# A change to a kernel

A Trainium2 kernel in raw Bass for eight cores. Each change is traced through the code before it is run; then its result is given, and at the end why.

## The inputs

From the reference program:

~~~python
kernel_name = 'mk_seq_postln_d1_jaxref_1024_6d8f92'
def setup_inputs(seed: int = 0):
    np.random.seed(seed)
    _w = jnp.asarray
    def _L0_attn_setup():
        import jax, jax.numpy as jnp
        import numpy as np
        import math
        B, S, DM, H = (4, 4096, 1024, 16)
        HD = DM // H
        key = jax.random.key(seed)
        ks = jax.random.split(key, 5)
        def xavier(k, shape):
            bound = math.sqrt(6.0 / (shape[0] + shape[1]))
            return jax.random.uniform(k, shape, jnp.float32, -bound, bound)
        return {'x': jax.random.normal(ks[0], (B, S, DM), jnp.float32), 'Wq': xavier(ks[1], (DM, DM)), 'Wk': xavier(ks[2], (DM, DM)), 'Wv': xavier(ks[3], (DM, DM)), 'Wfc': xavier(ks[4], (DM, DM))}
    _L0_attn_in = _L0_attn_setup()
    def _L0_ffn_setup():
        import jax, jax.numpy as jnp
        import numpy as np
        B, S, DIM = (4, 4096, 1024)
        BASE_COUPLING = 0.1
        NUM_CYCLES = 3
        def _gelu(x):
            return jax.nn.gelu(x, approximate=False)
        def _coupling_net(h, w1, b1, w2, b2, w3, b3, w4, b4):
            h = _gelu(h @ w1 + b1)
            h = _gelu(h @ w2 + b2)
            h = _gelu(h @ w3 + b3)
            return jax.nn.sigmoid(h @ w4 + b4)
        def _global_net(h, w1, b1, w2, b2, w3, b3):
            h = _gelu(h @ w1 + b1)
            h = _gelu(h @ w2 + b2)
            return jax.nn.sigmoid(h @ w3 + b3)
        def _twist(x):
            o_r, o_i, p_r, p_i = jnp.split(x, 4, axis=-1)
            return jnp.concatenate([p_r, -p_i, -o_r, o_i], axis=-1)
        key = jax.random.key(seed)
        ks = jax.random.split(key, 9)
        d = DIM
        def w(k, fan_in, fan_out):
            return jax.random.normal(k, (fan_in, fan_out), dtype=jnp.float32) / np.sqrt(fan_in).astype(np.float32)
        inp = {'x': jax.random.normal(ks[0], (B, S, d), dtype=jnp.float32)}
        cn_dims = [(d, d), (d, d // 2), (d // 2, d // 4), (d // 4, 1)]
        for i, (a, b) in enumerate(cn_dims):
            inp[f'cn_w{i + 1}'] = w(ks[1 + i], a, b)
            inp[f'cn_b{i + 1}'] = jnp.zeros((b,), dtype=jnp.float32)
        gc_dims = [(d, d // 2), (d // 2, d // 4), (d // 4, 1)]
        for i, (a, b) in enumerate(gc_dims):
            inp[f'gc_w{i + 1}'] = w(ks[5 + i], a, b)
            inp[f'gc_b{i + 1}'] = jnp.zeros((b,), dtype=jnp.float32)
        inp['adaptive_range'] = jnp.full((1,), 0.2, dtype=jnp.float32)
        return inp
    _L0_ffn_in = _L0_ffn_setup()
    _d = {
        "L0_attn_x": _L0_attn_in["x"],
        "L0_attn_Wq": _L0_attn_in["Wq"],
        "L0_attn_Wk": _L0_attn_in["Wk"],
        "L0_attn_Wv": _L0_attn_in["Wv"],
        "L0_attn_Wfc": _L0_attn_in["Wfc"],
        "L0_ffn_cn_w1": _L0_ffn_in["cn_w1"],
        "L0_ffn_cn_b1": _L0_ffn_in["cn_b1"],
        "L0_ffn_cn_w2": _L0_ffn_in["cn_w2"],
        "L0_ffn_cn_b2": _L0_ffn_in["cn_b2"],
        "L0_ffn_cn_w3": _L0_ffn_in["cn_w3"],
        "L0_ffn_cn_b3": _L0_ffn_in["cn_b3"],
        "L0_ffn_cn_w4": _L0_ffn_in["cn_w4"],
        "L0_ffn_cn_b4": _L0_ffn_in["cn_b4"],
        "L0_ffn_gc_w1": _L0_ffn_in["gc_w1"],
        "L0_ffn_gc_b1": _L0_ffn_in["gc_b1"],
        "L0_ffn_gc_w2": _L0_ffn_in["gc_w2"],
        "L0_ffn_gc_b2": _L0_ffn_in["gc_b2"],
        "L0_ffn_gc_w3": _L0_ffn_in["gc_w3"],
        "L0_ffn_gc_b3": _L0_ffn_in["gc_b3"],
        "L0_ffn_adaptive_range": _L0_ffn_in["adaptive_range"],
    }
    _x0 = _d["L0_attn_x"]
    _d["L0_attn_x"] = jax.random.normal(jax.random.fold_in(jax.random.key(seed), 1), (16, 2048, 1024), dtype=_x0.dtype)
    del _x0
    return _d
~~~

## The kernel

This version passes the check below. Parts that the changes do not touch are left out, as marked.

~~~python
import numpy as np
from contextlib import ExitStack
import concourse.bass as bass
import concourse.mybir as mybir
from concourse.bass_utils import run_bass_kernel_spmd
F32 = mybir.dt.float32
BF16 = mybir.dt.bfloat16
AF = mybir.ActivationFunctionType
ALU = mybir.AluOpType
AX = mybir.AxisListType
NCORES = 8
NTOK = 4096
D = 1024
NB = 8
NU = 128
NT = 32
LN_EPS = 1e-5
NEG = -1.0e30
LAG_S = 18
LAG_T = 19
LAG_FC = 23
LAG_X = 25
NSLOT = 151
QKV_ORD = {0: 0, 1: 1, 2: 2, 4: 3, 5: 4, 6: 5, 8: 6, 9: 7, 10: 8, 12: 9, 13: 10, 14: 11}
F_FIRST = {0: 2, 1: 1, 2: 1}
DENSE = []
SLOT_D = [[] for _ in range(NSLOT)]
IDX = {}
def add_dense(kind, a, c, slot=None):
    IDX[(kind, a, c)] = len(DENSE)
    if slot is not None:
        SLOT_D[slot].append(len(DENSE))
    DENSE.append((kind, a, c))
# ... lines 34 to 52 left out
N_ATT_DENSE = IDX[("Y", 1, 0)]
EVN, ADDN, BANK, PREV = [], [], [], []
# ... lines 55 to 62 left out
def build_nc():
    nc = bass.Bass("TRN2", target_bir_lowering=False)
    es = ExitStack()
    def din(name, shape):
        return nc.dram_tensor(name, shape, F32, kind="ExternalInput")
# ... lines 68 to 81 left out
    dout = nc.dram_tensor("out", [NTOK, D], F32, kind="ExternalOutput")
    sD_ = nc.dram_tensor("s_scr", [NT, 128, D], F32, kind="Internal")
    x1D = nc.dram_tensor("x1_scr", [NT, 128, D], BF16, kind="Internal")
    gD = nc.dram_tensor("g_scr", [NB, 1536], F32, kind="Internal")
    vD = nc.dram_tensor("v_scr", [2, 512, D], BF16, kind="Internal")
    BASE = (nc.sbuf_base + 63) // 64 * 64
    def at(name, cols, dtype, o):
        t = nc.alloc_sbuf_tensor_at(name, [128, cols], dtype, offset=BASE + o)
        assert BASE + o + cols * mybir.dt.size(dtype) <= nc.sbuf_top, name
        return t
# ... lines 92 to 98 left out
    QX = at("QX", 8192, BF16, 98304)
    KX = at("KX", 8192, BF16, 114688)
# ... lines 101 to 104 left out
    PT = [at("PT%d" % i, 512, BF16, 177408 + 1024 * i) for i in range(2)]
# ... lines 106 to 123 left out
    coef = [at("coef%d" % i, 20, F32, 29824 + 128 * i) for i in range(2)]
    ctmp = at("ctmp", 128, F32, 30080)
    yY = [at("Y0", 4096, F32, 147712), at("Y1", 4096, F32, 98304)]
    zZ = [at("Z0", 4096, F32, 81920), at("Z1", 4096, F32, 114688)]
    h1 = [at("h1%d" % i, 4096, BF16, 131072 + 8192 * i) for i in range(2)]
    h2 = at("h2", 2048, BF16, 164096)
    h3 = at("h3", 1024, BF16, 168192)
    th = at("th", 512, F32, 170240)
    tmp = [at("tmp%d" % i, 512, F32, 172288 + 2048 * i) for i in range(4)]
    tmv = [at("tmv%d" % i, 512, F32, o) for i, o in enumerate((205056, 207104, 30720))]
    G = [at("G%d" % i, 1536, F32, 49152 + 6144 * i) for i in range(2)]
    al2 = at("al2", 512, F32, 61440)
    be2 = at("be2", 512, F32, 63488)
    sL = [at("sL%d" % i, 1024, F32, 180480 + 4096 * i) for i in range(3)]
    oT = [at("oT%d" % i, 1024, F32, 192768 + 4096 * i) for i in range(3)]
    co = [209152]
    def col(name, cols, dtype):
        t = at(name, cols, dtype, co[0])
        co[0] += (cols * mybir.dt.size(dtype) + 31) // 32 * 32
        return t
    pk = col("pk_sb", 24, F32)
    st = col("st", NT * 12, F32)
# ... lines 146 to 156 left out
    def bank(name):
        return es.enter_context(nc.psum_tensor(name, [128, 512], F32))
    S = [bank("S0"), bank("S1")]
    TB = bank("T")
    AVB = bank("AV")
    XB = bank("X")
    DB = [bank("D0"), bank("D1"), bank("D2")]
# ... lines 164 to 167 left out
    def sem(name):
        return es.enter_context(nc.semaphore(name))
    def sems(name, k):
        return [sem(name + str(i)) for i in range(k)]
    sDN, sS, sT, sAV, sX, sL2, sL3, sL4, sGP = (
        sem(n) for n in ("sDN", "sS", "sT", "sAV", "sX", "sL2", "sL3", "sL4", "sGP"))
    sEXP, sEV, sPT, sAVe, sXe, sHA, sHB, sH2, sH3, sTH, sFA, sGA = (
        sem(n) for n in ("sEXP", "sEV", "sPT", "sAVe", "sXe", "sHA", "sHB", "sH2", "sH3",
                         "sTH", "sFA", "sGA"))
    sNM, sRC, sNORM, sAVo, sADD, sBN, sAG, sXB, sRED, sG, sM, sV, sA, sFN, sCO, sWN, sGC, sAB = (
        sem(n) for n in ("sNM", "sRC", "sNORM", "sAVo", "sADD", "sBN", "sAG", "sXB", "sRED",
                         "sG", "sM", "sV", "sA", "sFN", "sCO", "sWN", "sGC", "sAB"))
    sRS, sCF, sPAD = sem("sRS"), sem("sCF"), sem("sPAD")
    dXT, dWA, dQK, dVs, dVl = sems("dXT", 2), sems("dWA", 4), sems("dQK", 2), sems("dVs", 2), sems("dVl", 2)
    dXR, dSst, dX1, dX1L = sems("dXR", 2), sems("dSst", 2), sems("dX1", 2), sems("dX1L", 2)
    dSL, dO = sems("dSL", 3), sems("dO", 3)
    dMK, dID, dPK, dW1, dW2, dG, dGs = (sem(n) for n in ("dMK", "dID", "dPK", "dW1", "dW2", "dG", "dGs"))
    B1C, B2C, B3C, GB1, GB2 = 0, 8, 12, 15, 19
    def tensor_program(te):
        def scores(u):
            b, uu = divmod(u, 16)
# ... lines 189 to 201 left out
        def transposes(u):
            te.wait_ge(sNORM, u + 1)
            if u == 0:
                te.wait_ge(dID, 16)
            else:
                te.wait_ge(sPT, u)
            for g in range(4):
                mm = te.transpose(TBh[:, g * 128:(g + 1) * 128],
                                  Pn[u % 2][:, g * 128:(g + 1) * 128], ident[:, :])
            mm.then_inc(sT, 1)
        def weighted_sum(u):
# ... lines 213 to 218 left out
            if u >= 1:
                te.wait_ge(sAVe, u)
                te.wait_ge(sAVo, u)
            for g in range(4):
                mm = te.matmul(AVB[:, g * 128:(g + 1) * 128],
# ... lines 224 to 227 left out
        def x1_transposes(j):
            te.wait_ge(sXB, j + 1)
            if j >= 1:
                te.wait_ge(sXe, j)
            for k in range(8):
                mm = te.transpose(XBh[:, k * 128:(k + 1) * 128],
                                  x1b[j % 2][:, k * 128:(k + 1) * 128], ident[:, :])
            mm.then_inc(sX, 1)
        def dense(i):
            kind, a, c = DENSE[i]
            if PREV[i] is not None:
                te.wait_ge(sEV, EVN[PREV[i]])
                if ADDN[PREV[i]]:
                    te.wait_ge(sADD, ADDN[PREV[i]])
            if c == 0:
                if kind == "V":
                    te.wait_ge(dXT[a % 2], 16 * (a // 2 + 1))
                if kind in "VQK" and a == 0:
                    te.wait_ge(dWA["VQK".index(kind)], 16)
                if kind == "FC":
                    if a == 0:
                        te.wait_ge(dWA[3], 16)
                    te.wait_ge(sAVe, 4 * a + 4)
                    te.wait_ge(sAVo, 4 * a + 4)
                if kind == "Y":
                    te.wait_ge(dX1L[a % 2], 64 * (a // 2 + 1))
                    if a == 0:
                        te.wait_ge(dW1, 16)
                if kind == "Z" and a == 0:
                    te.wait_ge(sWN, 1)
            out = DB[BANK[i]][:, :]
            for k in range(8):
                if kind == "V":
                    l = xT[a % 2][:, k * 512 + (c // 2) * 128: k * 512 + (c // 2) * 128 + 128]
                    r = wv[:, k * 1024 + (c % 2) * 512: k * 1024 + (c % 2) * 512 + 512]
                elif kind == "FC":
                    l = attT[:, (a % 4) * 1024 + k * 128: (a % 4) * 1024 + k * 128 + 128]
                    r = wfc[:, k * 1024 + c * 512: k * 1024 + c * 512 + 512]
                else:
                    if kind == "Z" and k < 4:
                        l = w1n[:, k * 1024 + c * 128: k * 1024 + c * 128 + 128]
                    else:
                        w = {"Q": wq, "K": wk, "Y": w1, "Z": w1}[kind]
                        kk = k - 4 if kind == "Z" else k
                        l = w[:, kk * 1024 + c * 128: kk * 1024 + c * 128 + 128]
                    r = xT[a % 2][:, k * 512:(k + 1) * 512]
                mm = te.matmul(out, l, r, start=(k == 0), stop=(k == 7))
            mm.then_inc(sDN, 1)
        def layer2(q, ks):
            n, c = divmod(q, 3)
            if ks[0] == 0:
                if q == 0:
                    te.wait_ge(sEXP, NU)
                    te.wait_ge(sPT, NU)
                    te.wait_ge(sAVe, NU)
                    te.wait_ge(sAVo, NU)
                    te.wait_ge(dW2, 96)
                else:
                    te.wait_ge(sH2, 4 * q)
            if q == 1:
                te.wait_ge(sGA, 3)
            for k in ks:
                if c == 0:
                    te.wait_ge(sHA, 8 * n + k + 1)
                else:
                    te.wait_ge(sHB, 16 * n + 8 * (c - 1) + k + 1)
                for m in range(4):
                    mm = te.matmul(L2B[m][:, :], w2[:, k * 512 + m * 128: k * 512 + m * 128 + 128],
                                   h1[q % 2][:, k * 512:(k + 1) * 512],
                                   start=(k == 0), stop=(k == 7))
            if ks[-1] == 7:
                mm.then_inc(sL2, 1)
        def layer3(q):
            if q == 0:
                te.wait_ge(sXe, NT)
                te.wait_ge(sEV, EVN[N_ATT_DENSE - 1])
                te.wait_ge(sADD, 2 * NT)
            else:
                te.wait_ge(sTH, q)
            for k in range(4):
                te.wait_ge(sH2, 4 * q + k + 1)
                for m in range(2):
                    mm = te.matmul(L3B[m][:, :], w3[:, k * 256 + m * 128: k * 256 + m * 128 + 128],
                                   h2[:, k * 512:(k + 1) * 512], start=(k == 0), stop=(k == 3))
            mm.then_inc(sL3, 1)
        def layer4(q):
            te.wait_ge(sH3, 2 * q + 2)
            for k in range(2):
                mm = te.matmul(XB[:, :], w4[:, k * 128:(k + 1) * 128], h3[:, k * 512:(k + 1) * 512],
                               start=(k == 0), stop=(k == 1))
            mm.then_inc(sL4, 1)
        def global1():
            te.wait_ge(sGC, 1)
            te.wait_ge(sH2, 4)
            for m in range(4):
                for k in range(8):
                    mm = te.matmul(S[0][:, m * 2: m * 2 + 2], gw1[:, k * 512 + m * 128: k * 512 + m * 128 + 128],
                                   gc[:, k * 2: k * 2 + 2], start=(k == 0), stop=(k == 7))
            mm.then_inc(sGP, 1)
        def global2():
            te.wait_ge(sGA, 1)
            for m in range(2):
                for k in range(4):
                    mm = te.matmul(S[1][:, m * 2: m * 2 + 2], gw2[:, k * 256 + m * 128: k * 256 + m * 128 + 128],
                                   gh1[:, k * 2: k * 2 + 2], start=(k == 0), stop=(k == 3))
            mm.then_inc(sGP, 1)
        def global3():
            te.wait_ge(sGA, 2)
            for k in range(2):
                mm = te.matmul(TB[:, 0:2], gw3[:, k * 128:(k + 1) * 128], gh2[:, k * 2: k * 2 + 2],
                               start=(k == 0), stop=(k == 1))
            mm.then_inc(sGP, 1)
        for t in range(NSLOT):
# ... lines 341 to 352 left out
            if t == NSLOT - 3:
                dense(N_ATT_DENSE)
                layer2(0, range(8))
            if t >= LAG_X and (t - LAG_X) % 4 == 0 and (t - LAG_X) // 4 < NT:
                x1_transposes((t - LAG_X) // 4)
        for n in range(NB):
            q = 3 * n
            f = [IDX[("YZ"[i // 8], n + 1, i % 8)] for i in range(16)] if n + 1 < NB else []
            if n > 0:
                layer2(q, range(8))
                for i in f[0:1]:
                    dense(i)
                layer3(q)
                for i in f[1:2]:
                    dense(i)
                layer4(q)
                for i in f[2:4]:
                    dense(i)
                f = f[4:]
            else:
                dense(f[1])
                layer3(q)
                dense(f[2])
                global1()
                dense(f[3])
                global2()
                layer4(q)
                global3()
                dense(f[4])
                dense(f[5])
                f = f[6:]
            layer2(q + 1, range(0, 4))
            for i in f[0:1]:
                dense(i)
            layer2(q + 1, range(4, 8))
            for i in f[1:2]:
                dense(i)
            layer3(q + 1)
            for i in f[2:3]:
                dense(i)
            layer4(q + 1)
            gap = 4 if n > 0 else 2
            for i in f[3:3 + gap]:
                dense(i)
            f = f[3 + gap:]
            for j in range(4):
                layer2(q + 2, range(2 * j, 2 * j + 2))
                for i in f[j:j + 1]:
                    dense(i)
            for i in f[4:5]:
                dense(i)
            layer3(q + 2)
            layer4(q + 2)
    def scalar_program(a):
        def exps(u):
            a.wait_ge(sNM, u + 1)
            if u >= 3:
                a.wait_ge(sNORM, u - 2)
            for g in range(4):
                j = (u % 3) * 4 + g
                ins = a.activation(Pe[u % 3][:, g * 128:(g + 1) * 128], S[u % 2][:, g * 128:(g + 1) * 128],
                                   AF.Exp, bias=nm[:, j:j + 1], scale=1.0, accum_out=ls[:, j:j + 1])
            ins.then_inc(sEXP, 1)
        def evict(i):
            kind, b, c = DENSE[i]
            src = DB[BANK[i]][:, :]
            a.wait_ge(sDN, i + 1)
            if kind == "V":
                v = 4 * b + c // 2
                if v >= 2:
                    a.wait_ge(dVs[v % 2], 16 * (v // 2))
                a.activation(Vs[v % 2][:, (c % 2) * 512: (c % 2) * 512 + 512], src, AF.Copy).then_inc(sEV, 1)
            elif kind == "Q":
                if c == 0 and b >= 1:
                    a.wait_ge(dQK[1], 64 * b)
                a.activation(Qs[:, c * 512:(c + 1) * 512], src, AF.Copy, scale=0.125).then_inc(sEV, 1)
            elif kind == "K":
                a.activation(Ks[:, c * 512:(c + 1) * 512], src, AF.Copy).then_inc(sEV, 1)
            else:
                if b == 0 and kind == "Z":
                    a.wait_ge(dQK[1], 64 * NB)
                if b == 1:
                    a.wait_ge(sS, NU)
                if b >= 2:
                    a.wait_ge(sA, 16 * (b - 1))
                dst = (yY if kind == "Y" else zZ)[b % 2]
                a.activation(dst[:, c * 512:(c + 1) * 512], src, AF.Copy).then_inc(sEV, 1)
        def evict_pt(u):
            a.wait_ge(sT, u + 1)
            if u >= 2:
                a.wait_ge(sAV, u - 1)
            a.activation(PT[u % 2][:, :], TBh[:, 0:512], AF.Copy).then_inc(sPT, 1)
        def evict_even(u):
            j = u // 4
            a.wait_ge(sAV, u + 1)
            if u % 4 == 0 and j >= 4:
                a.wait_ge(sDN, IDX[("FC", j - 4, 1)] + 1)
            a.activation(bass.AP(attT, (j % 4) * 1024 + (u % 4) * 32, [[4096, 64], [8, 4], [128, 8], [1, 8]]),
                         bass.AP(AVB, 0, [[512, 64], [128, 4], [16, 8], [1, 8]]), AF.Copy).then_inc(sAVe, 1)
        def evict_x1(j):
            a.wait_ge(sX, j + 1)
            if j >= 2:
                a.wait_ge(sRED, j - 1)
                a.wait_ge(dX1[j % 2], 16 * (j // 2))
            a.activation(x1T[j % 2][:, :], XBh[:, :], AF.Copy).then_inc(sXe, 1)
        def gelu_first(n, k):
            q = 3 * n
            a.wait_ge(sEV, EVN[IDX[("Y", n, k)]])
            if q >= 2:
                a.wait_ge(sL2, q - 1)
            else:
                a.wait_ge(sAV, NU)
            a.activation(h1[q % 2][:, k * 512:(k + 1) * 512], yY[n % 2][:, k * 512:(k + 1) * 512],
                         AF.Gelu, bias=pk[:, B1C + k:B1C + k + 1]).then_inc(sHA, 1)
        def gelu_next(q, k):
            n, c = divmod(q, 3)
            u = 16 * n + 8 * (c - 1) + k
            a.wait_ge(sA, u + 1)
            if q >= 2:
                a.wait_ge(sL2, q - 1)
            a.activation(h1[q % 2][:, k * 512:(k + 1) * 512], tmp[k % 4][:, :],
                         AF.Gelu, bias=pk[:, B1C + k:B1C + k + 1]).then_inc(sHB, 1)
        def gelu2(q):
            a.wait_ge(sL2, q + 1)
            if q >= 1:
                a.wait_ge(sL3, q)
            for m in range(4):
                a.activation(h2[:, m * 512:(m + 1) * 512], L2B[m][:, :], AF.Gelu,
                             bias=pk[:, B2C + m:B2C + m + 1]).then_inc(sH2, 1)
        def gelu3(q):
            a.wait_ge(sL3, q + 1)
            if q >= 1:
                a.wait_ge(sL4, q)
            for m in range(2):
                a.activation(h3[:, m * 512:(m + 1) * 512], L3B[m][:, :], AF.Gelu,
                             bias=pk[:, B3C + m:B3C + m + 1]).then_inc(sH3, 1)
        def tanh(q):
            a.wait_ge(sL4, q + 1)
            if q >= 1:
                a.wait_ge(sG, q)
            if q == 0:
                a.wait_ge(sCO, 1)
            a.activation(th[:, :], XB[:, :], AF.Tanh, bias=cc[:, 0:1], scale=0.5).then_inc(sTH, 1)
        def final_a(j):
            n, i = divmod(j, 4)
            cf = coef[n % 2]
            a.wait_ge(sCF, n + 1)
            a.wait_ge(dSL[j % 3], 16 * (j // 3 + 1))
            if j >= 3:
                a.wait_ge(dO[j % 3], 32 * (j // 3))
            a.activation(oT[j % 3][:, 0:512], sL[j % 3][:, 0:512], AF.Identity,
                         bias=cf[:, 12 + i:13 + i], scale=cf[:, i:i + 1])
            a.activation(oT[j % 3][:, 512:1024], sL[j % 3][:, 512:1024], AF.Identity,
                         bias=cf[:, 16 + i:17 + i], scale=cf[:, i:i + 1]).then_inc(sFA, 1)
        def gelu_global(out, src, w, colbase):
            for m in range(w):
                ins = a.activation(out[:, m * 2:m * 2 + 2], src[:, m * 2:m * 2 + 2], AF.Gelu,
                                   bias=pk[:, colbase + m:colbase + m + 1])
            ins.then_inc(sGA, 1)
        for t in range(NSLOT):
# ... lines 513 to 527 left out
                    gelu_first(0, k)
            if t == NSLOT - 3:
                evict(N_ATT_DENSE)
            if t >= LAG_X and (t - LAG_X) % 4 == 0 and (t - LAG_X) // 4 < NT:
                evict_x1((t - LAG_X) // 4)
        for n in range(NB):
            q = 3 * n
            f = [IDX[("YZ"[i // 8], n + 1, i % 8)] for i in range(16)] if n + 1 < NB else []
            prev = [4 * (n - 1) + i for i in range(4)] if n > 0 else []
            gelu2(q)
            if n > 0:
                for i in f[0:1]:
                    evict(i)
                gelu3(q)
                for i in f[1:2]:
                    evict(i)
                tanh(q)
                for i in f[2:3]:
                    evict(i)
                gelu_next(q + 1, 0)
                for i in f[3:4]:
                    evict(i)
                f = f[4:]
            else:
                evict(f[1])
                gelu3(q)
                evict(f[2])
                a.wait_ge(sGP, 1)
                gelu_global(gh1, S[0], 4, GB1)
                evict(f[3])
                a.wait_ge(sGP, 2)
                gelu_global(gh2, S[1], 2, GB2)
                tanh(q)
                a.wait_ge(sGP, 3)
                a.activation(gth[:, :], TB[:, 0:2], AF.Tanh, bias=cc[:, 1:2], scale=0.5).then_inc(sGA, 1)
                evict(f[4])
                gelu_next(q + 1, 0)
                evict(f[5])
                f = f[6:]
            for k in range(1, 6):
                gelu_next(q + 1, k)
            for i in f[0:1]:
                evict(i)
            gelu_next(q + 1, 6)
            gelu_next(q + 1, 7)
            gelu2(q + 1)
            for j in prev[0:1]:
                final_a(j)
            for i in f[1:2]:
                evict(i)
            gelu3(q + 1)
            for i in f[2:3]:
                evict(i)
            tanh(q + 1)
            gap = 4 if n > 0 else 2
            g, f = f[3:3 + gap], f[3 + gap:]
            for j in prev[1:2]:
                final_a(j)
            for i in g[0:1]:
                evict(i)
            for j in prev[2:3]:
                final_a(j)
            for i in g[1:-1]:
                evict(i)
            gelu_next(q + 2, 0)
            gelu_next(q + 2, 1)
            if gap > 1:
                for i in g[-1:]:
                    evict(i)
            for k in range(2, 8):
                if n + 1 < NB and k % 2 == 0:
                    gelu_first(n + 1, k // 2 - 1)
                gelu_next(q + 2, k)
                if k % 2 == 1:
                    for i in f[k // 2 - 1: k // 2]:
                        evict(i)
            for i in f[3:4]:
                evict(i)
            gelu2(q + 2)
            for i in f[4:5]:
                evict(i)
            for j in prev[3:4]:
                final_a(j)
            gelu3(q + 2)
            tanh(q + 2)
            if n + 1 < NB:
                for k in range(3, 8):
                    gelu_first(n + 1, k)
        for i in range(4):
            final_a(4 * (NB - 1) + i)
    def vector_program(v):
        def negmax(u):
            v.wait_ge(sS, u + 1)
            if u >= 3:
                v.wait_ge(sEXP, u - 2)
            j = (u % 3) * 4
            v.tensor_reduce(nm[:, j:j + 4], S[u % 2][:, :].rearrange("p (g t) -> p g t", g=4),
                            AX.X, ALU.max, negate=True).then_inc(sNM, 1)
        def normalise(u):
            j = (u % 3) * 4
            v.wait_ge(sEXP, u + 1)
            v.reciprocal(rl[:, j:j + 4], ls[:, j:j + 4]).then_inc(sRC, 1)
            v.wait_ge(sRC, u + 1)
            if u >= 2:
                v.wait_ge(sT, u - 1)
            v.tensor_tensor(Pn[u % 2][:, :].rearrange("p (g t) -> p g t", g=4),
                            Pe[u % 3][:, :].rearrange("p (g t) -> p g t", g=4),
                            bass.AP(rl, j, [[12, 128], [1, 4], [0, 128]]), ALU.mult).then_inc(sNORM, 1)
        def evict_odd(u):
            j = u // 4
            v.wait_ge(sAVe, u + 1)
            if u % 4 == 0 and j >= 4:
                v.wait_ge(sDN, IDX[("FC", j - 4, 1)] + 1)
            v.tensor_copy(bass.AP(attT, 64 * 4096 + (j % 4) * 1024 + (u % 4) * 32,
                                  [[4096, 64], [8, 4], [128, 8], [1, 8]]),
                          bass.AP(AVB, 8, [[512, 64], [128, 4], [16, 8], [1, 8]])).then_inc(sAVo, 1)
        def residual(i):
            _, j, h = DENSE[i]
            v.wait_ge(sDN, i + 1)
            if h == 0:
                v.wait_ge(dXR[j % 2], 16 * (j // 2 + 1))
                if j >= 2:
                    v.wait_ge(dSst[j % 2], 16 * (j // 2))
            v.tensor_tensor(sT_[j % 2][:, h * 512:(h + 1) * 512], DB[BANK[i]][:, :],
                            xr[j % 2][:, h * 512:(h + 1) * 512], ALU.add).then_inc(sADD, 1)
        def statistics(j):
            for h in range(2):
                v.wait_ge(sADD, 2 * j + 1 + h)
                v.bn_stats(st[:, j * 12 + h * 6: j * 12 + h * 6 + 6],
                           sT_[j % 2][:, h * 512:(h + 1) * 512]).then_inc(sBN, 1)
            v.wait_ge(sBN, 2 * j + 2)
            v.bn_aggr(ag[:, j * 2:j * 2 + 2], st[:, j * 12:j * 12 + 12]).then_inc(sAG, 1)
        def x1_bf(j):
            v.wait_ge(sRS, j + 1)
            if j >= 2:
                v.wait_ge(sX, j - 1)
            v.tensor_scalar(x1b[j % 2][:, :], sT_[j % 2][:, :], ag[:, j * 2:j * 2 + 1], rs[:, j:j + 1],
                            ALU.subtract, ALU.mult).then_inc(sXB, 1)
        def token_sum(j):
            v.wait_ge(sXe, j + 1)
            v.tensor_reduce(red[:, j * 8:j * 8 + 8], x1T[j % 2][:, :].rearrange("p (k t) -> p k t", k=8),
                            AX.X, ALU.add).then_inc(sRED, 1)
        def coupling(q):
            n, c = divmod(q, 3)
            v.wait_ge(sTH, q + 1)
            if n >= 2 and c == 0:
                v.wait_ge(dGs, 16 * (n - 1))
            v.tensor_scalar(G[n % 2][:, c * 512:(c + 1) * 512], th[:, :], cc[:, 3:4],
                            cc[:, 4 + n // 4:5 + n // 4], ALU.mult, ALU.add).then_inc(sG, 1)
        def cycle_two(n):
            g1 = G[n % 2][:, 0:512]
            y, z = yY[n % 2], zZ[n % 2]
            u0 = 16 * n
            v.wait_ge(sG, 3 * n + 1)
            v.wait_ge(sEV, EVN[IDX[("Z", n, 7)]])
            for k in range(9):
                if k < 8:
                    if u0 + k >= 4:
                        v.wait_ge(sHB, u0 + k - 3)
                    v.tensor_tensor(tmp[k % 4][:, :], z[:, k * 512:(k + 1) * 512], g1, ALU.mult).then_inc(sM, 1)
                if k >= 1:
                    v.wait_ge(sM, 16 * n + k)
                    v.tensor_tensor(tmp[(k - 1) % 4][:, :], tmp[(k - 1) % 4][:, :],
                                    y[:, (k - 1) * 512:k * 512], ALU.add).then_inc(sA, 1)
        def cycle_three(n):
            g1, g2 = G[n % 2][:, 0:512], G[n % 2][:, 512:1024]
            y, z = yY[n % 2], zZ[n % 2]
            u0 = 16 * n + 8
            v.wait_ge(sG, 3 * n + 2)
            v.scalar_tensor_tensor(al2[:, :], g1, -1.0, g2, ALU.mult, ALU.mult).then_inc(sAB, 1)
            v.tensor_tensor(be2[:, :], g1, g2, ALU.add).then_inc(sAB, 1)
            v.wait_ge(sAB, 3 * n + 1)
            v.tensor_scalar(al2[:, :], al2[:, :], 1.0, None, ALU.add).then_inc(sAB, 1)
            for k in range(9):
                if k < 8:
                    v.wait_ge(sHB, u0 + k - 3)
                    if k == 0:
                        v.wait_ge(sAB, 3 * n + 2)
                    if k >= 3:
                        v.wait_ge(sA, u0 + k - 2)
                    elif n >= 1:
                        v.wait_ge(sA, 16 * n)
                    v.tensor_tensor(tmv[k % 3][:, :], z[:, k * 512:(k + 1) * 512], be2[:, :],
                                    ALU.mult).then_inc(sV, 1)
                    if k == 0:
                        v.wait_ge(sAB, 3 * n + 3)
                    v.tensor_tensor(tmp[k % 4][:, :], y[:, k * 512:(k + 1) * 512], al2[:, :],
                                    ALU.mult).then_inc(sM, 1)
                if k >= 1:
                    v.wait_ge(sM, 16 * n + 8 + k)
                    v.wait_ge(sV, 8 * n + k)
                    v.tensor_tensor(tmp[(k - 1) % 4][:, :], tmp[(k - 1) % 4][:, :],
                                    tmv[(k - 1) % 3][:, :], ALU.add).then_inc(sA, 1)
        def final_v(j):
            n, i = divmod(j, 4)
            cf = coef[n % 2]
            v.wait_ge(sFA, j + 1)
            o, s = oT[j % 3], sL[j % 3]
            v.scalar_tensor_tensor(o[:, 0:512], s[:, 512:1024], cf[:, 4 + i:5 + i], o[:, 0:512],
                                   ALU.mult, ALU.add)
            v.scalar_tensor_tensor(o[:, 512:1024], s[:, 0:512], cf[:, 8 + i:9 + i], o[:, 512:1024],
                                   ALU.mult, ALU.add).then_inc(sFN, 1)
        v.wait_ge(dPK, 16)
        v.tensor_scalar(cc[:, 0:1], pk[:, 14:15], 0.5, None, ALU.mult)
        v.tensor_scalar(cc[:, 1:2], pk[:, 21:22], 0.5, None, ALU.mult)
        v.tensor_scalar(cc[:, 2:3], pk[:, 22:23], 0.7, None, ALU.mult)
        v.tensor_scalar(cc[:, 3:4], pk[:, 22:23], 0.3, None, ALU.mult).then_inc(sCO, 1)
        for t in range(NSLOT):
            u, ut = t - LAG_S, t - LAG_T
# ... lines 737 to 755 left out
            if t == 126:
                v.wait_ge(dW1, 16)
                v.wait_ge(sDN, IDX[("Q", NB - 1, 7)] + 1)
                v.tensor_scalar(w1n[:, :], w1[:, 4096:8192], -1.0, None, ALU.mult).then_inc(sWN, 1)
        v.wait_ge(sRED, NT)
        v.tensor_reduce(gsum[:, :], bass.AP(red, 0, [[NT * 8, 128], [128, 2], [1, 8], [8, 16]]),
                        AX.X, ALU.add).then_inc(sRED, 1)
        v.wait_ge(sRED, NT + 1)
        v.tensor_scalar(bass.AP(gc, 0, [[16, 128], [1, 2], [2, 8]]),
                        bass.AP(gsum, 0, [[16, 128], [8, 2], [1, 8]]),
                        1.0 / 2048.0, None, ALU.mult).then_inc(sGC, 1)
        v.wait_ge(sGA, 3)
        v.wait_ge(sCO, 1)
        v.tensor_scalar(cc[:, 4:6], gth[:, :], cc[:, 2:3], 0.1, ALU.mult, ALU.add).then_inc(sCO, 1)
        v.wait_ge(sCO, 2)
        for n in range(NB):
            prev = [4 * (n - 1) + i for i in range(4)] if n > 0 else []
            coupling(3 * n)
            cycle_two(n)
            for j in prev[0:1]:
                final_v(j)
            coupling(3 * n + 1)
            cycle_three(n)
            for j in prev[1:4]:
                final_v(j)
            coupling(3 * n + 2)
        for i in range(4):
            final_v(4 * (NB - 1) + i)
    def gpsimd_program(g):
        def load_x(b):
            if b >= 2:
                g.wait_ge(sDN, IDX[("K", b - 2, 7)] + 1)
            g.dma_start(xT[b % 2][:, :], dxT.ap()[b]).then_inc(dXT[b % 2], 16)
        def rstd(j):
            g.wait_ge(sAG, j + 1)
            g.tensor_scalar(vt[:, 0:1], ag[:, j * 2 + 1:j * 2 + 2], LN_EPS, None, ALU.add)
            g.drain()
            g.tensor_tensor(rs[:, j:j + 1], vt[:, 0:1], mhalf[:, 0:1], ALU.pow).then_inc(sRS, 1)
        def coefficients(n):
# ... lines 795 to 797 left out
            def w(i):
                return ctmp[:, 4 * i:4 * i + 4]
            def stc(o):
                return bass.AP(st, 48 * n + o, [[NT * 12, 128], [12, 4]])
            def agc(o):
                return bass.AP(ag, 8 * n + o, [[NT * 2, 128], [2, 4]])
            g.wait_ge(sAG, 4 * n + 4)
            g.tensor_tensor(w(0), stc(7), stc(10), ALU.add)
            g.tensor_tensor(w(1), stc(1), stc(4), ALU.add)
# ... lines 807 to 844 left out
            if n >= 2:
                g.wait_ge(sFN, 4 * (n - 1))
            g.tensor_tensor(cf[:, 0:4], w(14), w(24), ALU.mult)
            g.tensor_tensor(cf[:, 4:8], w(13), w(24), ALU.mult)
# ... lines 849 to 858 left out
            g.drain()
            g.tensor_scalar(cf[:, 12:16], w(30), -1.0, None, ALU.mult).then_inc(sCF, 1)
        load_x(0)
        g.dma_start(wv[:, :], dwv.ap()).then_inc(dWA[0], 16)
# ... lines 863 to 873 left out
        for t in range(NSLOT):
            if t % 16 == 0 and 2 <= t // 16 + 1 < NB:
                load_x(t // 16 + 1)
            if t == 118:
                g.wait_ge(sDN, IDX[("V", NB - 1, 7)] + 1)
                g.dma_start(w1[:, :], dw1.ap()).then_inc(dW1, 16)
            if t == 127:
                g.wait_ge(sDN, IDX[("K", NB - 1, 7)] + 1)
                g.dma_start(w2[:, :], dw2.ap()).then_inc(dW2, 16)
                g.dma_start(w3[:, :], dw3.ap()).then_inc(dW2, 16)
# ... lines 884 to 892 left out
    def sync_program(s):
        def load_xr(j):
            if j >= 2:
                s.wait_ge(sADD, 2 * j - 2)
            s.dma_start(xr[j % 2][:, :], dxr.ap()[j * 128:(j + 1) * 128, :]).then_inc(dXR[j % 2], 16)
        def store_v(v):
            b, tt = divmod(v, 4)
            s.wait_ge(sEV, EVN[IDX[("V", b, 2 * tt + 1)]])
            if b >= 2 and tt == 0:
                s.wait_ge(dVl[b % 2], 256 * (b // 2))
            row = (b % 2) * 512 + (tt % 2) * 256 + (tt // 2) * 32
            s.dma_start(bass.AP(vD, row * D, [[64 * D, 4], [D, 32], [1, D]]), Vs[v % 2][:, :]
                        ).then_inc(dVs[v % 2], 16)
        def gather_v(b):
            s.wait_ge(dVs[0], 32 * (b + 1))
            s.wait_ge(dVs[1], 32 * (b + 1))
            if b >= 2:
                s.wait_ge(sAV, 16 * (b - 1))
            for h in range(16):
                s.dma_start(bass.AP(V2[b % 2], h * 8 * 4160, [[4160, 8], [64, 64], [1, 64]]),
                            bass.AP(vD, (b % 2) * 512 * D + h * 64, [[64 * D, 8], [D, 64], [1, 64]])
                            ).then_inc(dVl[b % 2], 16)
        def shuffle(src, dst, b, half):
            for par in range(2):
                s.dma_start(bass.AP(dst, half * 4096 + par * 256, [[8192, 64], [512, 8], [1, 256]]),
                            bass.AP(src, par * 64 * 4096 + half * 256, [[4096, 64], [512, 8], [1, 256]])
                            ).then_inc(dQK[half], 16)
        def load_x1(n):
            b = IDX[("Z", n - 2, 7)] if n >= 2 else IDX[("K", 6 + n, 7)]
            s.wait_ge(sDN, b + 1)
            s.wait_ge(dX1[0], 32 * (n + 1))
            s.wait_ge(dX1[1], 32 * (n + 1))
            for i in range(4):
                s.dma_start(bass.AP(xT[n % 2], i * 128, [[4096, 128], [512, 8], [1, 128]]),
                            bass.AP(x1D, (4 * n + i) * 128 * D, [[D, 128], [128, 8], [1, 128]])
                            ).then_inc(dX1L[n % 2], 16)
        def load_s(j):
            if j >= 3:
                s.wait_ge(sFN, j - 2)
            else:
                s.wait_ge(sXB, NT)
                s.wait_ge(dSst[0], 16 * (NT // 2))
                s.wait_ge(dSst[1], 16 * (NT // 2))
            s.dma_start(sL[j % 3][:, :], sD_.ap()[j]).then_inc(dSL[j % 3], 16)
        def store_out(j):
            s.wait_ge(sFN, j + 1)
            s.dma_start(dout.ap()[j * 128:(j + 1) * 128, 768:1024], oT[j % 3][:, 0:256]).then_inc(dO[j % 3], 16)
            s.dma_start(dout.ap()[j * 128:(j + 1) * 128, 0:768], oT[j % 3][:, 256:1024]).then_inc(dO[j % 3], 16)
        def gather_g(n):
            s.wait_ge(sG, 3 * n + 3)
            if n >= 2:
                s.wait_ge(sCF, n - 1)
            s.dma_start(gD.ap()[n:n + 1, :], G[n % 2][0:1, :]).then_inc(dGs, 16)
            s.wait_ge(dGs, 16 * (n + 1))
            s.dma_start(gcol[n % 2][:, :], bass.AP(gD, n * 1536, [[1, 128], [128, 12]]),
                        allow_slow_non_contiguous=True).then_inc(dG, 16)
        s.dma_start(pk[:, :], dpk.ap()).then_inc(dPK, 16)
        load_xr(0)
        load_xr(1)
        for t in range(NSLOT):
# ... lines 953 to 970 left out
            if jf >= 0 and jf % 4 == 0 and jf // 4 < NT:
                j = jf // 4
                s.wait_ge(sADD, 2 * j + 2)
                s.dma_start(sD_.ap()[j], sT_[j % 2][:, :]).then_inc(dSst[j % 2], 16)
                if j + 2 < NT:
# ... lines 976 to 1012 left out
        def _(te):
            tensor_program(te)
        @block.scalar
        def _(a):
            scalar_program(a)
        @block.vector
        def _(v):
            vector_program(v)
        @block.gpsimd
        def _(g):
            gpsimd_program(g)
        @block.sync
        def _(s):
            sync_program(s)
    es.close()
    return nc
PERM = np.concatenate([np.arange(768, 1024), np.arange(0, 768)])
def kernel(**inputs):
    def f(name):
        return np.asarray(inputs[name], dtype=np.float32)
    def kmajor(w):
        k, n = w.shape
        return np.ascontiguousarray(w.reshape(k // 128, 128, n).transpose(1, 0, 2).reshape(128, -1))
    x = f("L0_attn_x")
    assert x.shape == (16, 2048, 1024)
    pk = np.zeros((128, 24), np.float32)
# ... lines 1039 to 1074 left out
~~~

## The check

Each version is built for the chip and then run in the instruction-level simulator with its race detector on. The run must end, and the outputs must be finite and agree with the reference within bounds. A version can fail by a data race, a semaphore race, a deadlock, NaN or inf, wrong values, a read of memory that it has not written, or a refusal by the build. The simulator fills memory that was never written with NaN and refuses most reads of bytes that still belong to an earlier tile.

## Change 1, to the kernel above

~~~diff
--- before.py
+++ after.py
@@ -130,10 +130,10 @@
     h3 = at("h3", 1024, BF16, 168192)
     th = at("th", 512, F32, 170240)
     tmp = [at("tmp%d" % i, 512, F32, 172288 + 2048 * i) for i in range(4)]
-    tmv = [at("tmv%d" % i, 512, F32, o) for i, o in enumerate((205056, 207104, 30720))]
+    tmv = [at("tmv%d" % i, 512, F32, o) for i, o in enumerate((207104, 30720))]
+    A1 = [at("A1%d" % i, 512, F32, o) for i, o in enumerate(
+        (18944, 20992, 23040, 25088, 27136, 61440, 63488, 205056))]
     G = [at("G%d" % i, 1536, F32, 49152 + 6144 * i) for i in range(2)]
-    al2 = at("al2", 512, F32, 61440)
-    be2 = at("be2", 512, F32, 63488)
     sL = [at("sL%d" % i, 1024, F32, 180480 + 4096 * i) for i in range(3)]
     oT = [at("oT%d" % i, 1024, F32, 192768 + 4096 * i) for i in range(3)]
     co = [209152]
@@ -174,9 +174,9 @@
     sEXP, sEV, sPT, sAVe, sXe, sHA, sHB, sH2, sH3, sTH, sFA, sGA = (
         sem(n) for n in ("sEXP", "sEV", "sPT", "sAVe", "sXe", "sHA", "sHB", "sH2", "sH3",
                          "sTH", "sFA", "sGA"))
-    sNM, sRC, sNORM, sAVo, sADD, sBN, sAG, sXB, sRED, sG, sM, sV, sA, sFN, sCO, sWN, sGC, sAB = (
+    sNM, sRC, sNORM, sAVo, sADD, sBN, sAG, sXB, sRED, sG, sM, sV, sA, sFN, sCO, sWN, sGC, sMB, sB = (
         sem(n) for n in ("sNM", "sRC", "sNORM", "sAVo", "sADD", "sBN", "sAG", "sXB", "sRED",
-                         "sG", "sM", "sV", "sA", "sFN", "sCO", "sWN", "sGC", "sAB"))
+                         "sG", "sM", "sV", "sA", "sFN", "sCO", "sWN", "sGC", "sMB", "sB"))
     sRS, sCF, sPAD = sem("sRS"), sem("sCF"), sem("sPAD")
     dXT, dWA, dQK, dVs, dVl = sems("dXT", 2), sems("dWA", 4), sems("dQK", 2), sems("dVs", 2), sems("dVl", 2)
     dXR, dSst, dX1, dX1L = sems("dXR", 2), sems("dSst", 2), sems("dX1", 2), sems("dX1L", 2)
@@ -359,7 +359,6 @@
             q = 3 * n
             f = [IDX[("YZ"[i // 8], n + 1, i % 8)] for i in range(16)] if n + 1 < NB else []
             if n > 0:
-                layer2(q, range(8))
                 for i in f[0:1]:
                     dense(i)
                 layer3(q)
@@ -381,28 +380,43 @@
                 dense(f[4])
                 dense(f[5])
                 f = f[6:]
-            layer2(q + 1, range(0, 4))
+            layer2(q + 1, range(0, 2))
             for i in f[0:1]:
                 dense(i)
-            layer2(q + 1, range(4, 8))
+            layer2(q + 1, range(2, 5))
             for i in f[1:2]:
                 dense(i)
-            layer3(q + 1)
+            layer2(q + 1, range(5, 8))
             for i in f[2:3]:
                 dense(i)
+            layer3(q + 1)
+            for i in f[3:4]:
+                dense(i)
             layer4(q + 1)
-            gap = 4 if n > 0 else 2
-            for i in f[3:3 + gap]:
+            for i in f[4:6]:
                 dense(i)
-            f = f[3 + gap:]
-            for j in range(4):
+            f = f[6:]
+            for j in range(3):
                 layer2(q + 2, range(2 * j, 2 * j + 2))
                 for i in f[j:j + 1]:
                     dense(i)
-            for i in f[4:5]:
-                dense(i)
+            if n > 0:
+                layer2(q + 2, range(6, 7))
+                for i in f[3:4]:
+                    dense(i)
+                layer2(q + 2, range(7, 8))
+                for i in f[4:5]:
+                    dense(i)
+            else:
+                layer2(q + 2, range(6, 8))
+                dense(f[3])
             layer3(q + 2)
+            if n + 1 < NB:
+                layer2(q + 3, range(8))
             layer4(q + 2)
+            if n > 0:
+                for i in f[5:6]:
+                    dense(i)
     def scalar_program(a):
         def exps(u):
             a.wait_ge(sNM, u + 1)
@@ -470,8 +484,8 @@
             a.wait_ge(sA, u + 1)
             if q >= 2:
                 a.wait_ge(sL2, q - 1)
-            a.activation(h1[q % 2][:, k * 512:(k + 1) * 512], tmp[k % 4][:, :],
-                         AF.Gelu, bias=pk[:, B1C + k:B1C + k + 1]).then_inc(sHB, 1)
+            src = A1[k] if c == 1 else tmp[k % 4]
+            a.activation(h1[q % 2][:, k * 512:(k + 1) * 512], src[:, :], AF.Gelu, bias=pk[:, B1C + k:B1C + k + 1]).then_inc(sHB, 1)
         def gelu2(q):
             a.wait_ge(sL2, q + 1)
             if q >= 1:
@@ -534,7 +548,7 @@
             q = 3 * n
             f = [IDX[("YZ"[i // 8], n + 1, i % 8)] for i in range(16)] if n + 1 < NB else []
             prev = [4 * (n - 1) + i for i in range(4)] if n > 0 else []
-            gelu2(q)
+            more = n + 1 < NB
             if n > 0:
                 for i in f[0:1]:
                     evict(i)
@@ -542,13 +556,9 @@
                 for i in f[1:2]:
                     evict(i)
                 tanh(q)
-                for i in f[2:3]:
-                    evict(i)
-                gelu_next(q + 1, 0)
-                for i in f[3:4]:
-                    evict(i)
-                f = f[4:]
+                f = f[2:]
             else:
+                gelu2(q)
                 evict(f[1])
                 gelu3(q)
                 evict(f[2])
@@ -560,59 +570,83 @@
                 tanh(q)
                 a.wait_ge(sGP, 3)
                 a.activation(gth[:, :], TB[:, 0:2], AF.Tanh, bias=cc[:, 1:2], scale=0.5).then_inc(sGA, 1)
-                evict(f[4])
-                gelu_next(q + 1, 0)
-                evict(f[5])
-                f = f[6:]
-            for k in range(1, 6):
-                gelu_next(q + 1, k)
+                f = f[4:]
+            gelu_next(q + 1, 0)
             for i in f[0:1]:
+                evict(i)
+            gelu_next(q + 1, 1)
+            for i in f[1:2]:
+                evict(i)
+            gelu_next(q + 1, 2)
+            gelu_next(q + 1, 3)
+            for i in f[2:3]:
+                evict(i)
+            gelu_next(q + 1, 4)
+            gelu_next(q + 1, 5)
+            for i in f[3:4]:
                 evict(i)
             gelu_next(q + 1, 6)
             gelu_next(q + 1, 7)
             gelu2(q + 1)
-            for j in prev[0:1]:
+            for i in f[4:5]:
+                evict(i)
+            gelu3(q + 1)
+            for i in f[5:6]:
+                evict(i)
+            tanh(q + 1)
+            if more:
+                gelu_first(n + 1, 0)
+                gelu_first(n + 1, 1)
+            for i in f[6:7]:
+                evict(i)
+            gelu_next(q + 2, 0)
+            if more:
+                gelu_first(n + 1, 2)
+            for i in f[7:8]:
+                evict(i)
+            f = f[8:]
+            gelu_next(q + 2, 1)
+            if more:
+                gelu_first(n + 1, 3)
+            gelu_next(q + 2, 2)
+            if more:
+                gelu_first(n + 1, 4)
+            for i in f[0:1]:
+                evict(i)
+            gelu_next(q + 2, 3)
+            if more:
+                gelu_first(n + 1, 5)
+            gelu_next(q + 2, 4)
+            if more:
+                gelu_first(n + 1, 6)
+            for i in f[1:2]:
+                evict(i)
+            gelu_next(q + 2, 5)
+            if more:
+                gelu_first(n + 1, 7)
+            for i in f[2:3]:
+                evict(i)
+            gelu_next(q + 2, 6)
+            if n > 0:
+                for i in f[3:4]:
+                    evict(i)
+                f = f[4:]
+            else:
+                f = f[3:]
+            gelu_next(q + 2, 7)
+            gelu2(q + 2)
+            for i in f[0:1]:
+                evict(i)
+            gelu3(q + 2)
+            for j in prev[0:3]:
+                final_a(j)
+            if more:
+                gelu2(q + 3)
+            tanh(q + 2)
+            for j in prev[3:4]:
                 final_a(j)
             for i in f[1:2]:
                 evict(i)
-            gelu3(q + 1)
-            for i in f[2:3]:
-                evict(i)
-            tanh(q + 1)
-            gap = 4 if n > 0 else 2
-            g, f = f[3:3 + gap], f[3 + gap:]
-            for j in prev[1:2]:
-                final_a(j)
-            for i in g[0:1]:
-                evict(i)
-            for j in prev[2:3]:
-                final_a(j)
-            for i in g[1:-1]:
-                evict(i)
-            gelu_next(q + 2, 0)
-            gelu_next(q + 2, 1)
-            if gap > 1:
-                for i in g[-1:]:
-                    evict(i)
-            for k in range(2, 8):
-                if n + 1 < NB and k % 2 == 0:
-                    gelu_first(n + 1, k // 2 - 1)
-                gelu_next(q + 2, k)
-                if k % 2 == 1:
-                    for i in f[k // 2 - 1: k // 2]:
-                        evict(i)
-            for i in f[3:4]:
-                evict(i)
-            gelu2(q + 2)
-            for i in f[4:5]:
-                evict(i)
-            for j in prev[3:4]:
-                final_a(j)
-            gelu3(q + 2)
-            tanh(q + 2)
-            if n + 1 < NB:
-                for k in range(3, 8):
-                    gelu_first(n + 1, k)
         for i in range(4):
             final_a(4 * (NB - 1) + i)
     def vector_program(v):
@@ -677,47 +711,51 @@
         def cycle_two(n):
             g1 = G[n % 2][:, 0:512]
             y, z = yY[n % 2], zZ[n % 2]
-            u0 = 16 * n
             v.wait_ge(sG, 3 * n + 1)
             v.wait_ge(sEV, EVN[IDX[("Z", n, 7)]])
+            if n >= 1:
+                v.wait_ge(sHB, 16 * n)
             for k in range(9):
                 if k < 8:
-                    if u0 + k >= 4:
-                        v.wait_ge(sHB, u0 + k - 3)
+                    if k >= 4:
+                        v.wait_ge(sA, 16 * n + k - 3)
                     v.tensor_tensor(tmp[k % 4][:, :], z[:, k * 512:(k + 1) * 512], g1, ALU.mult).then_inc(sM, 1)
                 if k >= 1:
                     v.wait_ge(sM, 16 * n + k)
-                    v.tensor_tensor(tmp[(k - 1) % 4][:, :], tmp[(k - 1) % 4][:, :],
+                    v.tensor_tensor(A1[k - 1][:, :], tmp[(k - 1) % 4][:, :],
                                     y[:, (k - 1) * 512:k * 512], ALU.add).then_inc(sA, 1)
+        def second_product(n, ks):
+            g1 = G[n % 2][:, 0:512]
+            y, z = yY[n % 2], zZ[n % 2]
+            for k in list(ks) + [ks[-1] + 1]:
+                if k in ks:
+                    if 8 * n + k >= 2:
+                        v.wait_ge(sB, 8 * n + k - 1)
+                    v.tensor_tensor(tmv[k % 2][:, :], y[:, k * 512:(k + 1) * 512], g1, ALU.mult).then_inc(sMB, 1)
+                if k - 1 in ks:
+                    v.wait_ge(sMB, 8 * n + k)
+                    v.wait_ge(sM, 16 * n + 8)
+                    v.tensor_tensor(z[:, (k - 1) * 512:k * 512], z[:, (k - 1) * 512:k * 512],
+                                    tmv[(k - 1) % 2][:, :], ALU.subtract).then_inc(sB, 1)
         def cycle_three(n):
-            g1, g2 = G[n % 2][:, 0:512], G[n % 2][:, 512:1024]
-            y, z = yY[n % 2], zZ[n % 2]
+            g2 = G[n % 2][:, 512:1024]
+            z = zZ[n % 2]
             u0 = 16 * n + 8
             v.wait_ge(sG, 3 * n + 2)
-            v.scalar_tensor_tensor(al2[:, :], g1, -1.0, g2, ALU.mult, ALU.mult).then_inc(sAB, 1)
-            v.tensor_tensor(be2[:, :], g1, g2, ALU.add).then_inc(sAB, 1)
-            v.wait_ge(sAB, 3 * n + 1)
-            v.tensor_scalar(al2[:, :], al2[:, :], 1.0, None, ALU.add).then_inc(sAB, 1)
             for k in range(9):
                 if k < 8:
-                    v.wait_ge(sHB, u0 + k - 3)
-                    if k == 0:
-                        v.wait_ge(sAB, 3 * n + 2)
-                    if k >= 3:
-                        v.wait_ge(sA, u0 + k - 2)
-                    elif n >= 1:
-                        v.wait_ge(sA, 16 * n)
-                    v.tensor_tensor(tmv[k % 3][:, :], z[:, k * 512:(k + 1) * 512], be2[:, :],
-                                    ALU.mult).then_inc(sV, 1)
-                    if k == 0:
-                        v.wait_ge(sAB, 3 * n + 3)
-                    v.tensor_tensor(tmp[k % 4][:, :], y[:, k * 512:(k + 1) * 512], al2[:, :],
-                                    ALU.mult).then_inc(sM, 1)
+                    if k < 4:
+                        v.wait_ge(sA, u0)
+                    else:
+                        v.wait_ge(sHB, u0 + k - 3)
+                    v.wait_ge(sB, 8 * n + k + 1)
+                    v.tensor_tensor(tmp[k % 4][:, :], z[:, k * 512:(k + 1) * 512], g2, ALU.mult).then_inc(sM, 1)
                 if k >= 1:
-                    v.wait_ge(sM, 16 * n + 8 + k)
-                    v.wait_ge(sV, 8 * n + k)
+                    v.wait_ge(sM, u0 + k)
                     v.tensor_tensor(tmp[(k - 1) % 4][:, :], tmp[(k - 1) % 4][:, :],
-                                    tmv[(k - 1) % 3][:, :], ALU.add).then_inc(sA, 1)
+                                    A1[k - 1][:, :], ALU.add).then_inc(sA, 1)
+                if 1 <= k <= 3:
+                    second_product(n, [4 + k])
         def final_v(j):
             n, i = divmod(j, 4)
             cf = coef[n % 2]
@@ -772,13 +810,14 @@
             prev = [4 * (n - 1) + i for i in range(4)] if n > 0 else []
             coupling(3 * n)
             cycle_two(n)
-            for j in prev[0:1]:
-                final_v(j)
+            second_product(n, [0, 1, 2, 3, 4])
             coupling(3 * n + 1)
             cycle_three(n)
-            for j in prev[1:4]:
+            for j in prev[0:3]:
                 final_v(j)
             coupling(3 * n + 2)
+            for j in prev[3:4]:
+                final_v(j)
         for i in range(4):
             final_v(4 * (NB - 1) + i)
     def gpsimd_program(g):
~~~

### Trace

1. Hunks in order.
- `tmv` shrinks to two buffers (207104, 30720). `A1` adds eight 2048-byte buffers at 18944 to 27136, 61440, 63488 and 205056. `al2`/`be2` go.
- `sAB` goes; `sMB` and `sB` arrive.
- Tensor queue: `layer2(q, range(8))` for n>0 moves to the previous trip, between `layer3(q + 2)` and `layer4(q + 2)`; the dense calls are spread differently.
- `gelu_next` reads `A1[k]` for c==1.
- Scalar queue: `gelu2(q + 3)` comes before `tanh(q + 2)`; `gelu_first` and `final_a` move.
- `cycle_two` writes `A1`; `second_product` rewrites `z` in place; `cycle_three` is rewritten.
- Vector main loop: `final_v` moves.

2. Space. `oT` ends at 192768+12288=205056, `A1[7]` ends at 207104, `tmv[0]` at 209152, where `co` starts. `tmv[1]` is 30720..32768, after `ctmp` (30080+512=30592). `A1[5]`, `A1[6]` are the old `al2`, `be2`; `G` ends at 61440. `A1[0..4]` covers 18944..29184, below `coef` at 29824. No overlap with a printed buffer.

3. What lives at 18944..29184? The allocations are left out. The size, 10240 bytes, equals `gw1` (4096 bf16 = 8192) plus `gw2` (1024 bf16 = 2048), which suggests those. In that case the last readers are `global1` and `global2`. The vector queue passes `v.wait_ge(sGA, 3)` before the loop; the third `sGA` follows `sGP` 3, and the Trainium skill's TensorE page has matmuls complete in program order. So the overlay would be ordered. The identity itself remains an inference.

4. `A1[5..7]` and `tmv[0]` are now first written in `cycle_two(0)` and `second_product(0)`, a little earlier than their predecessors in `cycle_three(0)`. Any older attention tenant is left out. `sRED` NT, `sGA` 3 and `sG` 1 precede the new writes, which bounds vector, scalar and tensor users; a DMA tenant cannot be judged.

5. Does the algebra hold? Old result: y(1-g1g2)+z(g1+g2). New: `A1` = z·g1+y, then z becomes z-y·g1, then `A1`+g2·(z-g1·y), which is y+g1z+g2z-g1g2y. Identical.

6. `cycle_two` by hand. For n=1 `v.wait_ge(sHB, 16)` makes every earlier `gelu_next` finished, so `tmp` and `A1` are free of scalar readers; those GELUs themselves waited for `sA` up to 16, so the vector adds that read `A1` are finished too. At k=4, `sA` 16n+1 means add 0 has finished reading `tmp[0]`; k=7 waits 16n+4, add 3. Add k-1 waits `sM` 16n+k, product k-1, which it reads. Count: 8 `sM` and 8 `sA` per pass.

7. `second_product(n, [0..4])`. k=0, n=0: no wait. k=2 waits `sB` 1, subtraction 0, which read `tmv[0]`. n=1, k=0 waits `sB` 7, the sixth-index subtraction of trip 0, same slot. The subtraction of k-1 waits `sMB` 8n+k and `sM` 16n+8, so all `cycle_two` reads of z are finished before z is overwritten. The final list entry k=5 does only subtraction 4. With `[5]` the list is 5, 6: product 5, then subtraction 5 at `sMB` 8n+6. Counts are 8 each per trip.

8. `cycle_three`. k=0..3 wait `sA` 16n+8, so `tmp` has no pending vector reader and `A1` is written. k=4 waits `sHB` u0+1, GELU 0 of the third cycle, which needs add 0, issued at k=1: no cycle. `sB` 8n+k+1 at k=5 needs subtraction 5, issued at loop trip 1; 6 and 7 come at trips 2 and 3, before k=6, 7. Last add (k=8) waits `sM` 16n+16. Removed waits on `sAB`, `sV` guarded only the removed buffers.

9. Are y and z overwritten too soon by `evict` for b=n+2? It waits `sA` 16(b-1), all adds of trip n. Those follow all eight `sB`, which follow all `sMB` reads of y. Closed.

10. Dense lists. n=0 tensor: 1, 2, 3, 4, 5, then 6 to 11, 12 to 14, and `dense(f[3])`=15. Scalar n=0: 1, 2, 3, then 4 to 11, 12 to 14, 15. n>0 tensor: 0, 1, 2, 3; 4 to 9; 10 to 14; `f[5:6]`=15. Scalar n>0: 0, 1; 2 to 9; 10 to 13; 14; 15 through `f[1:2]`. All in order, so `EVN` counts stand.

11. Can the queues lock? `PREV` is hidden; with `layer3` using a dense bank, two rotating banks is the tight assumption. n>0: scalar reaches evict 4 after `gelu_next(q+1, 3)`; tensor needs only GELUs 0, 1 for `layer2(q+1, range(0, 2))`, then dense 4 needs evict 2, already issued. Evict 5 follows GELU 5; dense 5 needs GELU 4 and evict 3. Evict 8 follows `tanh(q + 1)`; dense 8 needs evict 6. Evict 13 follows GELU 6, and dense 13 follows `range(6, 7)`. Dense 15 needs evict 13. Each dependence points backward.

12. Moved `layer2(q+3)`. It waits `sH2` 4(q+3), given by `gelu2(q+2)`, and `sHA` from `gelu_first(n + 1, k)`, all issued before that `gelu2`. `gelu_first` waits `sL2` q+2, so `layer2(q+1)` has left the shared `h1` half. `gelu2(q+3)` waits `sL3` q+3, so `layer3(q+2)` has read `h2`. `layer4(q+2)` waits only `sH3`, supplied by `gelu3(q+2)` before `gelu2(q+3)`. `layer3(q+3)` still waits `sTH` q+3. For n=0, `gelu_first(1, 0..7)` comes after evict 7.

13. Finals. Vector runs three `final_v`, then `coupling(3n+2)`, then the fourth. Scalar gives three `final_a` before `gelu2(q+3)` and `tanh(q+2)`, the fourth after. At n=2, j=7 waits `dO[1]` 64, the store of `final_v(4)`, which precedes the coupling. Within the printed queues no loop appears. The order of `store_out`, `load_s` and `gather_g` is left out.

14. Operands. The new vector instructions are plain fp32 SBUF elementwise forms starting at partition 0; `A1[k]` is [128, 512], as `tmp` was. Same-engine reads after writes, which the Trainium skill's VectorE page says the pipeline flush does not protect, each carry a semaphore here. Each new counter has a single incrementing engine in program order.

15. Weighing. No fault follows from the printed lines. The riskiest new access is the `A1[0..4]` write over unseen bytes, closed by `v.wait_ge(sGA, 3)` if those bytes are the global weights. The forecast is a pass; what remains is a possible race with a hidden tenant of the reused space.

Verdict before the run: it passes the check (chance of passing: 81 in 100).

### Result

The version passed the check. It also gave the right result on a Trainium2 chip.

## Why change 1 passed

A near version deadlocked:

~~~text
DeadlockException: Deadlock detected!
simulate(): machine quiescent with 5 timeline(s) still parked — deadlock:
  Core 0: ACT waits for PE, PE waits for ACT.
  Core 0: ACT is stuck at I-10196 (EventSemaphore, just before kernel.py:479): sL2 (Sem105) is 1 and must be >= 2. PE I-5772 (Matmult, kernel.py:295) would add 1, but comes 61 instructions after I-5711, where PE is stuck; 22 more instructions would add to it.
  Core 0: PE is stuck at I-5711 (EventSemaphore, just before kernel.py:295): sHB (Sem115) is 0 and must be >= 1. ACT I-10202 (Activation, kernel.py:488) would add 1, but comes 6 instructions after I-10196, where ACT is stuck; 127 more instructions would add to it.
[cut]
~~~

From that version to this one:

~~~diff
--- before.py
+++ after.py
@@ -572,7 +572,4 @@
                 a.activation(gth[:, :], TB[:, 0:2], AF.Tanh, bias=cc[:, 1:2], scale=0.5).then_inc(sGA, 1)
                 f = f[4:]
-            if more:
-                gelu_first(n + 1, 0)
-                gelu_first(n + 1, 1)
             gelu_next(q + 1, 0)
             for i in f[0:1]:
@@ -599,9 +596,11 @@
             tanh(q + 1)
             if more:
+                gelu_first(n + 1, 0)
+                gelu_first(n + 1, 1)
+            for i in f[6:7]:
+                evict(i)
+            gelu_next(q + 2, 0)
+            if more:
                 gelu_first(n + 1, 2)
-                gelu_first(n + 1, 3)
-            for i in f[6:7]:
-                evict(i)
-            gelu_next(q + 2, 0)
             for i in f[7:8]:
                 evict(i)
@@ -609,19 +608,21 @@
             gelu_next(q + 2, 1)
             if more:
-                gelu_first(n + 1, 4)
+                gelu_first(n + 1, 3)
             gelu_next(q + 2, 2)
             if more:
-                gelu_first(n + 1, 5)
+                gelu_first(n + 1, 4)
             for i in f[0:1]:
                 evict(i)
             gelu_next(q + 2, 3)
             if more:
-                gelu_first(n + 1, 6)
+                gelu_first(n + 1, 5)
             gelu_next(q + 2, 4)
             if more:
+                gelu_first(n + 1, 6)
+            for i in f[1:2]:
+                evict(i)
+            gelu_next(q + 2, 5)
+            if more:
                 gelu_first(n + 1, 7)
-            for i in f[1:2]:
-                evict(i)
-            gelu_next(q + 2, 5)
             for i in f[2:3]:
                 evict(i)
~~~

The scalar queue is in order, so a `gelu_first` placed too early holds every later GELU. `gelu_first(n + 1, k)` writes `h1[(3n+3) % 2]`, the half that `layer2(q + 1)` reads with q = 3n. It therefore has `a.wait_ge(sL2, q - 1)` with its own q = 3n+3: `sL2` 2 for n = 0. That second count comes only when `layer2(1)` ends, and `layer2(1)` needs `sHB` 1 to 8 from `gelu_next(1, 0..7)`.

The near version put `gelu_first(n + 1, 0)` and `(n + 1, 1)` ahead of `gelu_next(q + 1, 0)`. The message shows exactly that cycle. ACT is at I-10196 with `sL2` 1 and needing 2. PE is at I-5711 with `sHB` 0 and needing 1. The `sHB` increment, I-10202, stands behind the stuck wait, and the `sL2` increment, I-5772, behind the other.

In the passing version the first `gelu_first` follows `tanh(q + 1)`, so it also follows all eight `gelu_next(q + 1, k)` and `gelu2(q + 1)`. The latter has already waited for `sL2` q+2, the same count, so the later wait holds nothing. The deciding rule comes from the code's waits and from the Trainium skill's TensorE page, which gives ScalarE a strict FIFO queue; the message confirms it.

The trace in hindsight. The forecast was right. One sentence of step 8 is not exact: the removed `sV` waits guarded `tmv`, which shrinks to two buffers but is not removed. No fault follows, because `sMB` and `sB` now guard the reads and the reuse of `tmv`. 

Step 12 comes nearest to the real risk: it gives the wait as `sL2` q+2 and names the shared `h1` half. It uses the wait only to prove the buffer free, and does not ask whether ACT can reach it without holding back the GELUs that `layer2(q+1)` needs; step 11 covers only the dense bank rotation. The riskiest place in step 15, `A1[0..4]`, is a different one.

Step 3 rested on guessed tenants of the reused bytes, step 4 left unseen tenants open, step 11 rested on a guessed bank rotation, and step 13 on left-out sync order. The pass shows that no race or deadlock came of them in the simulator, and the correct chip result agrees; it does not confirm the guesses themselves.

To carry over. When a GELU for the next trip is hoisted on an in-order scalar queue, compute the count its buffer-reuse wait needs, and check that every ACT instruction which the PE needs to reach that count stands ahead of it.
